# A change to a kernel

A Trainium2 kernel in raw Bass. Each change is traced through the code before it is run; then its result is given, and at the end why.

## The inputs

From the reference program:

~~~python
kernel_name = 'mk_macaron_d1_jaxref_r8_83ef56'
~~~

The reference program's inputs, by name, type and shape:

~~~text
L0_attn_x: float32 [8, 512, 128]
L0_attn_wq: float32 [128, 128]
L0_attn_bq: float32 [128]
L0_attn_wk: float32 [128, 128]
L0_attn_bk: float32 [128]
L0_attn_wv: float32 [128, 128]
L0_attn_bv: float32 [128]
L0_attn_wo: float32 [128, 128]
L0_attn_bo: float32 [128]
L0_attn_gamma: float32 [128]
L0_attn_beta: float32 [128]
L0_ffn_router_w: float32 [64, 128]
L0_ffn_w_gate: float32 [64, 128, 96]
L0_ffn_w_up: float32 [64, 128, 96]
L0_ffn_w_down: float32 [64, 96, 128]
L0_ffn_ws_gate_up: float32 [128, 192]
L0_ffn_ws_down: float32 [96, 128]
~~~

## The kernel

This version passes the check below. Parts that the changes do not touch are left out, as marked.

~~~python
from contextlib import ExitStack
import concourse.bass as bass
from concourse import mybir
F32 = mybir.dt.float32
BF16 = mybir.dt.bfloat16
U32 = mybir.dt.uint32
I32 = mybir.dt.int32
ALU = mybir.AluOpType
ACT = mybir.ActivationFunctionType
X = mybir.AxisListType.X
P = 128
def macaron_kernel(nc, x_in, wq, bq, wk, bk, wv, bv, wo, bo, gamma, beta,
# ... lines 13 to 15 left out
    NT = T // P
    E, _, F = w_gate.shape
# ... lines 18 to 39 left out
    NBUF = 4
# ... lines 41 to 50 left out
    with ExitStack() as ctx:
        def sb(name, shape, dt=F32):
            return ctx.enter_context(nc.sbuf_tensor(name, shape, dt))
        def sem(name):
            return ctx.enter_context(nc.semaphore(name))
        def wait(eng, s, value):
            if isinstance(s, Event):
                s, value = s.sem, value + s.base
            if isinstance(value, int) and value <= 0:
                return
            eng.wait_ge(s, value)
        def wait_each(eng, *waits):
            ready, taken = [], []
            for s, value in waits:
                if isinstance(s, Event):
                    s, value = s.sem, value + s.base
                if not isinstance(value, int):
# ... lines 68 to 165 left out
        num_r = [carve(P) for _ in range(2)]
        den2_r = [carve(P) for _ in range(2)]
        cT_r = [carve(P) for _ in range(2)]
# ... lines 169 to 205 left out
                      exp_recip=NG, weights_ready=NG, keys_transposed=1, list_step=73,
                      slots_transposed=2, indices_ready=2, shared_up_in_psum=NG, shared_up_copied=NG, shared_silu=NG, shared_hidden=NG,
                      shared_out_in_psum=NG, shared_out_copied=NG, shared_added=NG - 3, shared_added_last=3, neg_mean=NG, slotsT_in_psum=NP2 // 2, slotsT_copied=NP2 // 2,
                      gate_up_in_psum=NQ, silu_ready=NQ, hidden_ready=NQ, hiddenT_in_psum=NQ, hiddenT_copied=NQ, y_in_psum=NQ,
                      weights_masked=NQ, weights_picked=NQ,
                      y_weighted=2 * NQ, pairs_matched=2 * NQ, repeats_found=2 * NQ, rows_step=2 * NQ, rows_ready=NQ, sums_in_psum=NQ,
                      sums_copied=NQ, slots_listed=2)
        for i in range(2):
            totals[f"xn_stored{i}"] = totals[f"weights_stored{i}"] = 16 * NG // 2
            totals[f"base_stored{i}"] = 16 * NG // 2
        for i in range(NQ // 2):
            totals[f"lists_loaded{i}"] = 16
        totals["lists_stored"] = 32
        totals["scattered"] = 16 * NP2
        for i in range(NGB):
            totals[f"gathered{i}"] = 16 * NP2 // NGB
        ffn_sems = {name: sem(name) for name in totals}
        class Event:
            def __init__(self, name, p):
                self.sem, self.base = ffn_sems[name], p * totals[name]
        class Ffn:
            def __init__(self, p):
                n = lambda s: Event(s, p)
                self.p = p
                self.tiles = [range(g * GT, (g + 1) * GT) for g in range(NG)]
                if p == 1:
                    self.tiles[-1:] = [range(NT - GT, NT - 1), range(NT - 1, NT)]
                self.parts = len(self.tiles)
                self.stat, self.aggr, self.ve, self.rs = n("stats_done"), n("var_ready"), n("eps_added"), n("rstd_ready")
                self.xn, self.xtp, self.xts = n("xn_ready"), n("xT_in_psum"), n("xT_copied")
                self.lg, self.mx = n("logits_in_psum"), n("neg_max")
                self.top, self.rep, self.key = n("top8_found"), n("top8_marked"), n("keys_ready")
                self.ex, self.es, self.den = n("exp_ready"), n("masked_exp"), n("exp_sum")
                self.rden, self.w = n("exp_recip"), n("weights_ready")
                self.nb = n("neg_mean")
                self.xns = [n(f"xn_stored{i}") for i in range(2)]
                self.ws = [n(f"weights_stored{i}") for i in range(2)]
                self.ktp = n("keys_transposed")
                self.rnd = n("list_step")
                self.slp = n("slots_transposed")
                self.idx = n("indices_ready")
                self.shp, self.shs, self.shh = n("shared_up_in_psum"), n("shared_silu"), n("shared_hidden")
                self.shc = n("shared_up_copied")
                self.sho, self.shy, self.shx = n("shared_out_in_psum"), n("shared_out_copied"), n("shared_added")
                self.shl = n("shared_added_last")
                self.gat = [n(f"gathered{i}") for i in range(NGB)]
                self.gtp, self.gts = n("slotsT_in_psum"), n("slotsT_copied")
                self.gu, self.sil, self.hid = n("gate_up_in_psum"), n("silu_ready"), n("hidden_ready")
                self.htp, self.htc = n("hiddenT_in_psum"), n("hiddenT_copied")
                self.pk1, self.pk = n("weights_masked"), n("weights_picked")
                self.y, self.ys = n("y_in_psum"), n("y_weighted")
                self.eq, self.dup = n("pairs_matched"), n("repeats_found")
                self.rst, self.row = n("rows_step"), n("rows_ready")
                self.sm, self.smc = n("sums_in_psum"), n("sums_copied")
                self.lst, self.lsd = n("slots_listed"), n("lists_stored")
                self.lrow = [n(f"lists_loaded{i}") for i in range(NQ // 2)]
                self.base = [n(f"base_stored{i}") for i in range(2)]
                self.sca = n("scattered")
        ffns = [Ffn(0), Ffn(1)]
        s_watt = sem("att_weights_loaded")
        s_wqk = sem("wqk_permuted")
        s_vini = sem("v_ring_filled")
        s_kini = sem("k_stacks_filled")
        s_kset = sem("stack_rows_set")
        s_xl = [sem(f"x_reloaded{g}") for g in range(NG)]
        a_xc = sem("a_x_centered")
        a_stat, a_aggr, a_ve, a_rs = sem("a_stats"), sem("a_var"), sem("a_eps"), sem("a_rstd")
        a_xn = sem("a_xn_ready")
        a_zb = sem("a_residual_ready")
        a_xb = sem("a_x_plus_beta")
        a_use = sem("a_misc_written")
        a_read = sem("a_misc_read")
        a_part1, a_res1, a_part2, a_parts = sem("a_part1"), sem("a_rest1"), sem("a_part2"), sem("a_parts_ready")
        a_stk = [sem(f"a_stack_loaded{i}") for i in range(NBUF)]
        a_late = sem("a_first_rest_loaded")
        a_mrow = [sem(f"a_max_rows_loaded{i}") for i in range(NBUF)]
        a_S, a_mx = sem("a_scores_in_psum"), sem("a_max_ready")
        a_pst, a_cst = sem("a_parts_stored"), sem("a_ctx_stored")
        a_hi, a_hl = sem("a_max_high"), sem("a_max_split")
        a_ST, a_P, a_PV = sem("a_scoresT_in_psum"), sem("a_exp_ready"), sem("a_pv_done")
        a_cx = sem("a_ctx_copied")
        a_cd = [sem(f"a_ctx_moved{i}") for i in range(2)]
        a_rc, a_ct = sem("a_recip"), sem("a_ctxT_ready")
        a_zs, a_za = sem("a_z_stats"), sem("a_z_var")
        a_zve, a_zrs = sem("a_z_eps"), sem("a_z_rstd")
        a_znm, a_zn = sem("a_z_neg_mean"), sem("a_z_normalised")
        a_fin1, a_fin = sem("a_final_scaled"), sem("a_final_added")
        uses = [("x", 0), ("q", 0), ("v", 0), ("x", 1), ("q", 1), ("v", 1), ("x", 2), ("q", 2), ("v", 2),
                ("x", 3), ("q", 3), ("m", 0)]
        for n in range(NT + 2):
            uses += [u for u in (("x", n + 4), ("m", n + 1), ("q", n + 4), ("v", n + 3), ("o", n - 2))
                     if 0 <= u[1] < NT]
        where = {u: i for i, u in enumerate(uses)}
        def use(kind, t):
            if isinstance(t, int):
                return where[kind, t]
            return 5 * t + (where[kind, 10] - 50)
        def lap(n, r, ring, per):
            return n * (per // ring) + (per - r * (per // ring))
        block = ctx.enter_context(nc.Block())
        @block.sync
        def _(sp):
            for c in range(4):
                part = slice(c * NT // 4, (c + 1) * NT // 4)
                sp.dma_start(x_sb[:, part, :], x_rows.rearrange("(i p) d -> p i d", p=P)[:, part, :]).then_inc(s_x[c], 16)
            sp.dma_start(rw_sb[:], router_w).then_inc(s_wr, 16)
            sp.dma_start(wsgu_sb[:], ws_gate_up).then_inc(s_wsh, 16)
            sp.dma_start(wsd_sb[:], ws_down).then_inc(s_wsh, 16)
            def attention_weights():
                sp.dma_start(wv_sb[:], wv).then_inc(s_watt, 16)
                sp.dma_start(wo_sb[:], wo.rearrange("(j d) n -> d j n", d=HD)).then_inc(s_watt, 16)
                for i, (w, b) in enumerate(((wq, bq), (wk, bk))):
                    sp.dma_start(wqk_raw[:, i * D:(i + 1) * D], w).then_inc(s_watt, 16)
                    sp.dma_start(bqk_sb[:, i:i + 1], b.rearrange("(j d o) -> d j o", d=HD, o=1), allow_slow_non_contiguous=True).then_inc(s_watt, 16)
                for jj in range(4):
                    sp.dma_start(bv_sb[jj * 32:(jj + 1) * 32, :].rearrange("p (k d) -> p k d", k=4),
                                 bv.rearrange("(o k jj d) -> jj o k d", o=1, k=4, jj=4)[jj].to_broadcast([32, 4, HD]))\
                      .then_inc(s_watt, 16)
                for t, b in ((bo_sb, bo), (gamma_sb, gamma), (beta_sb, beta)):
                    sp.dma_start(t[:], b.rearrange("(o c) -> o c", o=1).to_broadcast([P, D])).then_inc(s_watt, 16)
            def expert_weights(c):
                w, t = ((w_gate, wgu_sb[:, :, 0:F]), (w_up, wgu_sb[:, :, F:2 * F]), (w_down, wd_sb))[c // 8]
                part = slice(c % 8 * E // 8, (c % 8 + 1) * E // 8)
                sp.dma_start(t[:, part, :], w.rearrange("e k n -> k e n")[:, part, :]).then_inc(s_wexp, 16)
            def store_weights(f, g, r):
                ts = f.tiles[g]
                wait(sp, f.w, g + 1)
                sp.dma_start(xw_dram[f.p].rearrange("(i p) c -> p i c", p=P)[:, ts.start:ts.stop, D:XW],
                             w_r[r].rearrange("p (i e) -> p i e", i=GT)[:, 0:len(ts), :]).then_inc(f.ws[r].sem, 16)
            def ffn(f):
                def store_w(g, r):
                    store_weights(f, g, r)
                if f.p == 0:
                    for g in range(NG):
                        if g:
                            store_w(g - 1, (g - 1) % 2)
                        expert_weights(2 * g)
                        expert_weights(2 * g + 1)
                    store_w(NG - 1, 1)
                    for c in range(2 * NG, 24):
                        expert_weights(c)
                def store_base(g, r):
                    wait(sp, f.shx if g < NG - 3 else f.shl, g + 1 if g < NG - 3 else g - (NG - 3) + 1)
                    sp.dma_start(acc_dram[f.p][T:2 * T, :].rearrange("(i p) d -> p i d", p=P)[:, bass.ds(g * GT, GT), :],
                                 x_sb[:, bass.ds(g * GT, GT), :]).then_inc(f.base[r].sem, 16)
                def store_list(h):
                    wait(sp, f.lst, h + 1)
                    sp.dma_start(list_dram[f.p][h], slots[0:E, h * HC:(h + 1) * HC]).then_inc(f.lsd.sem, 16)
# ... lines 354 to 384 left out
            def attention():
                def max_rows(t, r):
                    sp.wait_ge(a_read, use("m", t) + 1)
# ... lines 388 to 392 left out
                def queries_load(t, r):
                    parts = parts_dram[r].rearrange("g c (d j) s -> (c d) g (j s)", d=HD)
                    for first, last, row in PAIRS:
                        n = (last - first) * HD
                        if isinstance(t, int) and t == 0 and row >= LR:
# ... lines 398 to 411 left out
                def stack_load(t, r):
                    wait_each(sp, (a_ST, 16 * (t - 3)), (a_pst, 16 * t + 16))
                    queries_load(t, r)
                    if isinstance(t, int) and t == 0:
# ... lines 416 to 420 left out
                def ctx_load(t, r):
                    wait_each(sp, (a_use, use("o", t - 2) + 1 if not isinstance(t, int) or t >= 2 else 0),
                              (a_cst, 16 * t + 16))
                    for k, dst in enumerate((num_r, den2_r)):
# ... lines 425 to 444 left out
                def step(n, r, end=NT):
                    mid = not isinstance(n, int)
# ... lines 447 to 488 left out
        def _(pool):
# ... lines 490 to 532 left out
            def route_weights(f, g, r):
# ... lines 534 to 539 left out
                pool.tensor_tensor(w, e_r[r].rearrange("p (j e) -> p j e", j=GT)[:, 0:n, :], kk, ALU.mult)\
# ... lines 541 to 543 left out
                pool.tensor_tensor(w, w, den_r[r][:, 0:n].unsqueeze(2).to_broadcast([P, n, E]), ALU.mult).then_inc(f.w.sem, 1)
            def ffn(f):
                def shared_mul(g, r):
# ... lines 547 to 549 left out
                    pool.tensor_tensor(shh[r][0:F, :], shs[r][0:F, :], shu[r][0:F, :], ALU.mult).then_inc(f.shh.sem, 1)
# ... lines 551 to 600 left out
                        gather(k)
                if f.p == 1:
                    return
                clear_stacks()
                pool.wait_ge(s_watt, 16 * 13)
                root(0, 1)
                normal(0, 0)
                root(1, GT)
                normal(1, 1)
                residual(0, 0)
                residual(1, 1)
                for t in (2, 3):
                    normal(t, t)
                    residual(t, t)
            def clear_stacks():
                wait(pool, ffns[0].smc, NQ)
                pool.memset(v_all, 1.0).then_inc(s_vini, 1)
                pool.wait_ge(s_vini, 1)
            def center(t, r):
                if t == GT:
                    root(GT, NT)
                normal(t, r)
                residual(t, r)
            def root(first, last):
                nth = {1: 1, GT: 2, NT: 3}[last]
                pool.wait_ge(a_aggr, last)
                pool.tensor_scalar(rstd[:, first:last], mv[:, first:last, 1], LN_EPS, None, ALU.add).then_inc(a_ve, 1)
                pool.wait_ge(a_ve, nth)
                pool.tensor_tensor(rstd[:, first:last], rstd[:, first:last], power[:, first:last], ALU.pow).then_inc(a_rs, 1)
                pool.wait_ge(a_rs, nth)
            def normal(t, r):
                xt = x_sb[:, bass.ds(t, 1), :].rearrange("p a d -> p (a d)")
                wait(pool, a_use, use("x", t - 2) + 1 if not isinstance(t, int) or t >= 2 else 0)
                wait(pool, a_zb, t - 1)
                pool.tensor_tensor(xn_r[r % 2], xt, mv[:, bass.ds(t, 1), 0].to_broadcast([P, D]), ALU.subtract)\
                    .then_inc(a_xc, 1)
                pool.wait_ge(a_xc, t + 1)
                pool.tensor_tensor(xn_r[r % 2], xn_r[r % 2], rstd[:, bass.ds(t, 1)].to_broadcast([P, D]), ALU.mult)\
                    .then_inc(a_xn, 1)
            def residual(t, r):
                xt = x_sb[:, bass.ds(t, 1), :].rearrange("p a d -> p (a d)")
                pool.wait_ge(a_xn, t + 1)
                pool.tensor_tensor(z_sb[:, bass.ds(t * P, P)], xn_r[r % 2], bo_sb[:], ALU.add).then_inc(a_zb, 1)
                pool.tensor_tensor(xt, xt, beta_sb[:], ALU.add).then_inc(a_xb, 1)
            def split(t, r):
                p1, p2, p3 = [part_r[r % 2].rearrange("p (g c s) -> p c g s", g=NH, c=2 * NPART)
                              [:, c:2 * NPART - c:2 * NPART - 1 - 2 * c] for c in range(NPART)]
                qk, res = [b[r % 2].rearrange("p (qk g s) -> p qk g s", qk=2, g=NH) for b in (qk_r, res_r)]
                waits = [(a_read, use("q", t) + 1)]
                if not isinstance(t, int) or t >= 2:
                    waits.append((a_pst, 16 * (t - 1)))
                if t == 2:
                    waits.append((a_parts, 2))
                wait_apart(pool, *waits)
                pool.tensor_copy(p1, qk).then_inc(a_part1, 1)
                pool.wait_ge(a_part1, t + 1)
                pool.tensor_tensor(res, qk, p1, ALU.subtract).then_inc(a_res1, 1)
                wait_apart(pool, (a_res1, t + 1))
                pool.tensor_copy(p2, res).then_inc(a_part2, 1)
                pool.wait_ge(a_part2, t + 1)
                pool.tensor_tensor(p3, res, p2, ALU.subtract).then_inc(a_parts, 1)
            def attention():
                def z_rstd(g):
                    ts = ffns[1].tiles[g]
                    tiles = slice(ts.start, ts.stop)
                    pool.wait_ge(a_za, ts.stop)
                    pool.tensor_scalar(rstdz[:, tiles], mvz[:, tiles, 1], LN_EPS, None, ALU.add).then_inc(a_zve, 1)
                    pool.wait_ge(a_zve, g + 1)
                    pool.tensor_tensor(rstdz[:, tiles], rstdz[:, tiles], power[:, 0:len(ts)], ALU.pow).then_inc(a_zrs, 1)
                def z_gamma(g):
                    ts = ffns[1].tiles[g]
# ... lines 672 to 682 stand in the diff
                    if n >= 5 and n % GT == 1:
                        z_rstd((n - 5) // GT)
                    if n >= 6 and n % GT == 2:
                        z_gamma((n - 6) // GT)
# ... lines 687 to 692 stand in the diff
                route_weights(f, 1, 1)
                token_rstd(f, 6)
                z_rstd(7)
                route_weights(f, 2, 0)
                z_gamma(7)
                route_weights(f, 3, 1)
                token_rstd(f, 7)
                z_rstd(8)
                z_gamma(8)
                route_weights(f, 4, 0)
                token_rstd(f, 8)
                for g in range(5, f.parts):
                    route_weights(f, g, g % 2)
            ffn(ffns[0])
            attention()
            ffn(ffns[1])
        @block.vector
        def _(dve):
            def variance(first, last, stat, aggr):
                for i in range(first, last):
                    wait(dve, stat, i + 1)
                    dve.bn_aggr(mv[:, i, :], stats[:, i, :]).then_inc(aggr.sem if isinstance(aggr, Event) else aggr, 1)
            def token_stats(f, g):
                for i in range(g * GT, (g + 1) * GT):
                    dve.bn_stats(stats[:, i, :], x_sb[:, i, :]).then_inc(f.stat.sem, 1)
                variance(g * GT, (g + 1) * GT, f.stat, f.aggr)
            def v_copy(t, r):
                dve.wait_ge(a_use, use("v", t) + 1)
                wait(dve, a_PV, 4 * (t - 3))
                b = bv_sb[:].rearrange("p (k c) -> p k c", k=4).unsqueeze(1).to_broadcast([P, NH, 4, HD])
                dve.tensor_tensor(v_r[r][:, :, :, 0:HD], bank[7][:, 0:P].rearrange("p (g k c) -> p g k c", g=NH, k=4),
                                  b, ALU.add).then_inc(a_read, 1)
            def split(t, r):
                p1, p2, p3 = [part_r[r % 2].rearrange("p (g c s) -> p c g s", g=NH, c=2 * NPART)
                              [:, c:2 * NPART - c:2 * NPART - 1 - 2 * c] for c in range(NPART)]
                qk, res = [b[r % 2].rearrange("p (qk g s) -> p qk g s", qk=2, g=NH) for b in (qk_r, res_r)]
                dve.wait_ge(a_read, use("q", t) + 1)
                dve.tensor_copy(p1, qk).then_inc(a_part1, 1)
                dve.wait_ge(a_part1, t + 1)
                dve.tensor_tensor(res, qk, p1, ALU.subtract).then_inc(a_res1, 1)
                dve.wait_ge(a_res1, t + 1)
                dve.tensor_copy(p2, res).then_inc(a_part2, 1)
                dve.wait_ge(a_part2, t + 1)
                dve.tensor_tensor(p3, res, p2, ALU.subtract).then_inc(a_parts, 1)
            def neg_mean(f, g):
                tiles = slice(f.tiles[g].start, f.tiles[g].stop)
                wait(dve, f.rs, g + 1)
                dve.scalar_tensor_tensor(out=negm[:, tiles], in0=mv[:, tiles, 0], scalar=-1.0, in1=rstd[:, tiles],
                                         op0=ALU.mult, op1=ALU.mult).then_inc(f.nb.sem, 1)
            def neg_max(f, g, r):
                n = len(f.tiles[g])
                lg = bank[2 + r][:, 0:n * E].rearrange("p (j e) -> p j e", j=n)
                wait(dve, f.lg, g + 1)
                wait(dve, f.ex, g - 1)
                dve.tensor_reduce(m_r[r][:, 0:n], lg, X, ALU.max, negate=True).then_inc(f.mx.sem, 1)
            def top(f, g, r):
                ts = f.tiles[g]
                n = len(ts)
                d = d_r[r].rearrange("p (j e) -> p j e", j=GT)
                e = e_r[r].rearrange("p (j e) -> p j e", j=GT)
                top = top_r[r].rearrange("p (j e) -> p j e", j=GT)
                den = den_r[r][:, 0:n]
                kk = key.rearrange("p (i e) -> p i e", e=E)
                wait(dve, f.ex, g + 1)
                for j in range(n):
                    dve.max(top[:, j, :], e[:, j, :]).then_inc(f.top.sem, 1)
                for j in range(n):
                    wait(dve, f.top, ts[j] + 1)
                    dve.match_replace(d[:, j, :], top[:, j, :], e[:, j, :], 2.0).then_inc(f.rep.sem, 1)
                wait(dve, f.w, g - 1)
                dve.tensor_reduce(den, top[:, 0:n, :], X, ALU.add).then_inc(f.den.sem, 1)
                wait(dve, f.rep, ts.stop)
# ... lines 765 to 767 left out
            def ffn(f):
# ... lines 769 to 814 left out
                def open_blocks(h):
# ... lines 816 to 824 left out
                    for b in range(BT):
                        first = (h * BT + b) * HC
                        dve.scalar_tensor_tensor(out=candidates[:, first:first + HC], in0=block_key[:, part], scalar=float(b),
                                                 in1=block_bit[b][:, part], op0=ALU.subtract, op1=ALU.mult).then_inc(f.rnd.sem, 1)
# ... lines 829 to 832 left out
                def indices(h):
# ... lines 834 to 836 left out
                    link(dve.tensor_scalar(tok_row[:, cols], kc[:, cols], -1.0, float(2 * T), ALU.mult, ALU.add))
# ... lines 838 to 846 left out
                link(dve.scalar_tensor_tensor(out=KT, in0=bank[7][:], scalar=1.0, in1=block_base[:], op0=ALU.min, op1=ALU.mult))
# ... lines 848 to 853 left out
                def match(q):
# ... lines 855 to 858 left out
                    dve.scalar_tensor_tensor(out=same[s3][:, 0:P], in0=cols[:, 0:P], scalar=kc[:, 2 * q:2 * q + 1],
                                             in1=first_of[:, 0:P], op0=ALU.is_equal, op1=ALU.mult).then_inc(f.eq.sem, 1)
                    dve.scalar_tensor_tensor(out=same[s3][:, P:3 * P], in0=cols, scalar=kc[:, 2 * q + 1:2 * q + 2],
                                             in1=first_of[:, P:3 * P], op0=ALU.is_equal, op1=ALU.mult).then_inc(f.eq.sem, 1)
# ... lines 863 to 868 left out
                    dve.scalar_tensor_tensor(out=row, in0=count[r][:], scalar=float(T), in1=tok_row[:, 2 * q:2 * q + 2],
                                             op0=ALU.mult, op1=ALU.max).then_inc(f.rst.sem, 1)
                    wait(dve, f.rst, 2 * q + 1)
                    dve.scalar_tensor_tensor(out=spared, in0=row, scalar=float(2 * T), in1=spare[:],
                                             op0=ALU.is_ge, op1=ALU.mult).then_inc(f.rst.sem, 1)
# ... lines 874 to 876 left out
                def pick(q):
# ... lines 878 to 883 left out
                    dve.tensor_tensor(picked[r][:], given, group_of[:], ALU.mult).then_inc(f.pk1.sem, 1)
                    wait(dve, f.pk1, q + 1)
                    dve.tensor_reduce(pick_r[r][:], picked[r][:], X, ALU.add).then_inc(f.pk.sem, 1)
                def hidden(q):
# ... lines 888 to 890 left out
                    dve.tensor_tensor(hid[r].rearrange("p (j c) -> p j c", j=2), sil[r].rearrange("p (j c) -> p j c", j=2),
                                      bank[2 + r][:, 0:4 * F].rearrange("p (j c) -> p j c", j=2)[:, :, F:2 * F],
                                      ALU.mult).then_inc(f.hid.sem, 1)
# ... lines 894 to 902 left out
                match(0)
                hidden(0)
                pick(0)
                match(1)
                hidden(1)
                pick(1)
                merge_blocks(1)
                for q in range(NQ):
                    if q and q + 1 < NQ:
                        hidden(q + 1)
                    if q == 0:
                        sum_copy(q)
                    if q + 2 < NQ:
                        match(q + 2)
                    if q:
                        sum_copy(q)
                    if q + 2 < NQ:
                        pick(q + 2)
                    if q == 0:
                        open_blocks(1)
                    if q == 1:
                        top_tokens(1)
                    if q == 2:
                        indices(1)
                assert step[0] == totals["list_step"], step[0]
                def next_stats(g, now=False):
                    dve.wait_ge(s_xl[g], 16)
                    for j in range(GT):
                        dve.bn_stats(stats[:, bass.ds(g * GT + j, 1), :].rearrange("p a c -> p (a c)"),
                                     x_sb[:, bass.ds(g * GT + j, 1), :].rearrange("p a d -> p (a d)")).then_inc(a_stat, 1)
                        if now:
                            variance(j, j + 1, a_stat, a_aggr)
                if f.p == 1:
                    return
                for i in range(NBUF):
                    dve.memset(k_st[i][3 * P // 4:P, :].bitcast(F32), MINUS_ONES).then_inc(s_kset, 1)
                    dve.memset(q_st[i][CR:ER, QC // 2:QC], 0.0).then_inc(s_kset, 1)
                dve.wait_ge(s_kset, 2 * NBUF)
                for i in range(NBUF):
                    ins = dve.memset(k_st[i][CR:ER, 0:QC // 2], 0.0)
                ins.then_inc(s_kini, 1)
                dve.wait_ge(s_watt, 16 * 13)
                for i in range(2):
                    dve.tensor_copy(wqk_sb[:, i * D:(i + 1) * D].rearrange("k (d j) -> k d j", d=HD),
                                    wqk_raw[:, i * D:(i + 1) * D].rearrange("k (j d) -> k d j", d=HD)).then_inc(s_wqk, 1)
                next_stats(0, True)
                next_stats(1)
                next_stats(2)
                dve.wait_ge(s_vini, 1)
                split(0, 0)
                v_copy(0, 0)
                next_stats(3)
                next_stats(4)
                split(1, 1)
                v_copy(1, 1)
                for g in range(5, NG):
                    next_stats(g)
            def attention():
                variance(GT, NT, a_stat, a_aggr)
                def row_max(t, r, p):
                    dve.wait_ge(a_S, 8 * t + (p + 1))
                    src = psum[:, (p % 2) * 1024:(p % 2) * 1024 + 1024].rearrange("p (a k) -> p a k", a=2)
                    dve.tensor_reduce(mx_r[r % 2][:, p:p + 9:8], src, X, ALU.max).then_inc(a_mx, 1)
                def max_high(t, r):
                    dve.wait_ge(a_mx, 8 * t + 8)
                    dve.tensor_copy(mhl_r[r % 2][:, 0:4 * NH], mx_r[r % 2]).then_inc(a_hi, 1)
                def max_low(t, r):
                    dve.wait_ge(a_hi, t + 1)
                    dve.tensor_tensor(mhl_r[r % 2][:, 4 * NH:8 * NH], mx_r[r % 2], mhl_r[r % 2][:, 0:4 * NH],
                                      ALU.subtract).then_inc(a_hl, 1)
# ... lines 973 to 980 stand in the diff
                    dve.wait_ge(a_zb, t + 1)
                    z = z_sb[:, bass.ds(t * P, P)]
                    dve.tensor_tensor(z, bank[7][:, 0:P], z, ALU.add).then_inc(a_read, 1)
                def z_stats(t):
                    dve.wait_ge(a_read, use("o", t) + 1)
                    dve.bn_stats(statz[:, bass.ds(t, 1), :].rearrange("p a c -> p (a c)"),
                                 z_sb[:, bass.ds(t * P, P)]).then_inc(a_zs, 1)
                for p in range(8):
                    row_max(0, 0, p)
                    if p == 3:
                        v_copy(2, 2)
                max_high(0, 0)
                max_low(0, 0)
                for p in range(8):
                    row_max(1, 1, p)
                max_high(1, 1)
                max_low(1, 1)
                def z_var(g):
                    for t in ffns[1].tiles[g]:
                        dve.wait_ge(a_zs, t + 1)
                        dve.bn_aggr(mvz[:, t, :], statz[:, t, :]).then_inc(a_za, 1)
                def z_neg_mean(g):
                    ts = ffns[1].tiles[g]
                    tiles = slice(ts.start, ts.stop)
                    dve.wait_ge(a_zrs, g + 1)
                    dve.scalar_tensor_tensor(out=negm[:, tiles], in0=mvz[:, tiles, 0], scalar=-1.0, in1=rstdz[:, tiles],
                                             op0=ALU.mult, op1=ALU.mult).then_inc(a_znm, 1)
                def x_add(g):
                    ts = ffns[1].tiles[g]
                    z = z_sb[:, ts.start * P:ts.stop * P].rearrange("p (i d) -> p i d", d=P)
                    xs = x_sb[:, ts.start:ts.stop, :]
                    dve.wait_ge(a_xb, ts.stop)
                    dve.wait_ge(a_fin1, g + 1)
                    dve.tensor_tensor(xs, xs, z, ALU.add).then_inc(a_fin, 1)
                def x_stats(g, first=0, last=GT):
                    dve.wait_ge(a_fin, g + 1)
                    for i in ffns[1].tiles[g][first:last]:
                        dve.bn_stats(stats[:, i, :], x_sb[:, i, :]).then_inc(ffns[1].stat.sem, 1)
                def x_var(g):
                    ts = ffns[1].tiles[g]
                    variance(ts.start, ts.stop, ffns[1].stat, ffns[1].aggr)
                def xT_copy(g):
                    f = ffns[1]
                    wait(dve, f.xtp, g + 1)
                    wait(dve, f.xns[g % 2], 16 * (g // 2 + 1))
                    dve.tensor_copy(xT_all[:, g * GT * P:(g + 1) * GT * P], bank[g % 2][:]).then_inc(f.xts.sem, 1)
                def scored(g):
                    neg_max(ffns[1], g, g % 2)
                def routed(g):
                    top(ffns[1], g, g % 2)
                for n in range(NT):
                    r = n % NBUF
                    at = lambda k: (r + k) % NBUF
                    for p in range(8):
                        if n + 2 < NT:
                            row_max(n + 2, at(2), p)
                        if p == 0 and n >= 6 and n % GT == 2:
                            z_var((n - 6) // GT)
                        if p == 1 and n >= 8 and n % GT == 0:
                            neg_mean(ffns[1], (n - 8) // GT)
                        if p == 2 and n >= 2:
                            ctx_div(n - 2, at(-2))
                        if p == 3 and n >= 6 and n % GT == 2:
                            z_neg_mean((n - 6) // GT)
                        if p == 3 and n >= 7 and n % GT == 3:
                            x_add((n - 7) // GT)
                        if p == 4 and n + 3 < NT:
                            v_copy(n + 3, at(3))
                        if p in (5, 6) and n >= 7 and n % GT == 3:
                            x_stats((n - 7) // GT, 2 * (p - 5), 2 * (p - 4))
                        if p == 6 and n >= 2:
# ... lines 1052 to 1108 left out
        def _(act):
# ... lines 1110 to 1199 left out
            def attention():
                def xT_copy(t, r):
                    act.wait_ge(a_use, use("x", t) + 1)
                    act.activation(xTt_r[r % 2], bank[7][:, 0:P], ACT.Copy).then_inc(a_read, 1)
                def qk_copy(t, r):
                    act.wait_ge(a_use, use("q", t) + 1)
# ... lines 1206 to 1210 left out
                def max_copy(t, r):
                    act.wait_ge(a_use, use("m", t) + 1)
                    if not isinstance(t, int) or t >= 2:
                        act.wait_ge(a_mrow[(r - 2) % NBUF], lap(t - 2, (r - 2) % NBUF, NBUF, 16))
                    act.activation(mT_r[r % 2], bank[7][0:32, 0:P // 2].bitcast(BF16), ACT.Copy).then_inc(a_read, 1)
                def ctx_copy(t, r):
                    act.wait_ge(a_PV, 4 * t + 4)
                    if not isinstance(t, int) or t >= 2:
# ... lines 1219 to 1306 left out
        def _(pe):
# ... lines 1308 to 1411 left out
                    wait(pe, f.htc, q)
                    for j in range(2):
                        ins = pe.transpose(bank[4][0:F, j * P:(j + 1) * P], hid[r][:, j * F:(j + 1) * F], ident[:])
                    ins.then_inc(f.htp.sem, 1)
                def down_e(q):
                    r = q % 2
                    wait(pe, f.htc, q + 1)
                    wait(pe, f.ys, 2 * q)
                    for j in range(2):
                        for i in range(EG):
                            e = q % (NQ // 2) * 2 * EG + j * EG + i
                            ins = pe.matmul(bank[1][i * HC:(i + 1) * HC, j * D:(j + 1) * D],
                                            hT[r][0:F, j * P + i * HC:j * P + (i + 1) * HC], wd_sb[:, e, :],
                                            start=True, stop=True, tile_position=(0, i * HC))
                    ins.then_inc(f.y.sem, 1)
                def sums(q):
                    r = q % 2
                    a, b = same[q % 3][:, 0:P], same[q % 3][:, P:3 * P]
                    wait(pe, f.eq, 2 * q + 2)
                    wait(pe, f.ys, 2 * q + 2)
                    wait(pe, f.smc, q)
                    pe.matmul(bank[6][:, 0:D], a, y_r[r][:, 0:D], start=True, stop=False)
                    pe.matmul(bank[6][:, 0:D], b[:, 0:P], y_r[r][:, D:2 * D], start=False, stop=True)
                    pe.matmul(bank[6][:, D:2 * D], b[:, P:2 * P], y_r[r][:, D:2 * D], start=True, stop=True)\
                      .then_inc(f.sm.sem, 1)
                wait(pe, f.shc, NG)
                slots_t(0)
                gate_up(0)
                slots_t(1)
                wait(pe, f.shy, NG)
                hidden_t(0)
                for q in range(NQ):
                    if q + 1 < NQ:
                        gate_up(q + 1)
                    down_e(q)
                    if q == 2:
                        places(1)
                    if q + 2 < NQ:
                        slots_t(q + 2)
                    if q + 1 < NQ:
                        hidden_t(q + 1)
                    sums(q)
            pe.wait_ge(s_cst, 2)
            pe.wait_ge(s_wr, 16)
            pe.transpose(bank[7][:, 0:E], rw_sb[:], ident[0:E, 0:E]).then_inc(s_rwp, 1)
            def attention():
                def misc(kind, t):
                    i = use(kind, t)
                    wait(pe, a_read, i)
                def xT(t, r):
                    pe.wait_ge(a_xn, t + 1)
                    misc("x", t)
                    pe.transpose(bank[7][:, 0:P], xn_r[r % 2], ident[:]).then_inc(a_use, 1)
                def qk(t, r):
                    misc("q", t)
                    for i in range(2):
                        ins = pe.matmul(bank[7][:, i * P:(i + 1) * P], wqk_sb[:, i * D:(i + 1) * D], xTt_r[r % 2],
                                        start=True, stop=True)
                    ins.then_inc(a_use, 1)
                def v(t, r):
                    misc("v", t)
                    for g in range(NH):
                        for jj in range(4):
                            ins = pe.matmul(bank[7][jj * 32:(jj + 1) * 32, g * 32:(g + 1) * 32],
                                            xTt_r[r % 2][:, g * HS:(g + 1) * HS],
                                            wv_sb[:].rearrange("e (k jj d) -> e jj k d", k=4, jj=4)[:, jj, :, :],
                                            start=True, stop=True, tile_position=(0, jj * 32))
                    ins.then_inc(a_use, 1)
                def maxT(t, r):
                    pe.wait_ge(a_hl, t + 1)
                    misc("m", t)
                    pe.transpose(bank[7][0:32, 0:P // 2].bitcast(BF16), mhl_r[r % 2], identb[:]).then_inc(a_use, 1)
                def proj(t, r):
                    pe.wait_ge(a_ct, t + 1)
                    misc("o", t)
                    pe.matmul(bank[7][:, 0:D], cT_r[r % 2], wo_sb[:], start=True, stop=True).then_inc(a_use, 1)
                def scores(t, r, p):
                    g, qt = p // 4, p % 4
                    if p == 0:
                        pe.wait_ge(a_stk[r], lap(t, r, NBUF, 16 * 16) - (16 * 4 if r == 0 else 0))
                    wait(pe, a_mx, 8 * t + (p - 1))
                    low, high = slice(0, LR), slice(CR, ER)
                    cols = slice(qt * P, (qt + 1) * P)
                    pe.matmul(bank[2 * p % 4][:, :], heads(q_st[r], low, g)[:, cols], heads(k_st[r], low, g),
                              start=True, stop=True, tile_position=(0, 0))
                    pe.matmul(bank[2 * p % 4 + 1][:, :], heads(q_st[r], high, g)[:, cols], heads(k_st[r], high, g + 2),
                              start=True, stop=True, tile_position=(CR, 0)).then_inc(a_S, 1)
                def scores_t(t, r, tau):
                    kt, g = tau // 4, tau % 4
                    if tau == 0:
                        pe.wait_ge(a_mrow[r], lap(t, r, NBUF, 16))
                    if tau == 0 and isinstance(t, int) and t == 0:
                        pe.wait_ge(a_late, 16 * 4)
                    wait(pe, a_P, 16 * t + (tau - 1))
                    rows = slice(0, MR + 2)
                    keys = heads(k_st[r], rows, g)[:, kt * P:(kt + 1) * P]
                    pe.matmul(bank[4 + tau % 2][:, :], keys, heads(q_st[r], rows, g), start=True, stop=True)\
                      .then_inc(a_ST, 1)
                def pv(t, r, kt):
                    pe.wait_ge(a_P, 16 * t + (4 * kt + 4))
                    if kt == 0:
                        wait(pe, a_cx, t)
                        pe.wait_ge(a_read, use("v", t) + 1)
                    for g in range(NH):
                        ins = pe.matmul(bank[6][32 * g:32 * g + 32, :], v_r[r][:, g, kt, :], p_r[(4 * kt + g) % NPB],
                                        start=(kt == 0), stop=(kt == 3), tile_position=(0, 32 * g))
                    ins.then_inc(a_PV, 1)
                def step(n, r, end=NT):
                    mid = not isinstance(n, int)
                    at = lambda k: (r + k) % NBUF
                    for tau in range(16):
                        if tau == 0 and (mid or n + 4 < end):
                            xT(n + 4, r)
                        if tau == 6 and (mid or n + 4 < end):
                            qk(n + 4, r)
                        if tau == 10 and (mid or n + 3 < end):
                            v(n + 3, at(3))
                        if tau == 14 and (mid or n >= 2):
                            proj(n - 2, at(-2))
                        if not mid and n == NT - 2 and tau == 2:
                            pe.wait_ge(a_mx, 8 * NT)
                            transposes(ffns[1], 0, 0)
                        if not mid and (n, tau) in ((NT - 2, 10), (NT - 1, 2), (NT - 1, 10)):
                            g = 2 * (n - (NT - 2)) + tau // 8
                            transposes(ffns[1], g, g % 2)
                            logits(ffns[1], g - 1, (g - 1) % 2)
                        scores_t(n, r, tau)
                        if tau == 3 and (mid or n + 1 < end):
                            maxT(n + 1, at(1))
                        if tau == 3 and (mid or n >= 1):
                            pv(n - 1, at(-1), 3)
                        if tau % 4 == 3 and tau > 3:
                            pv(n, r, tau // 4 - 1)
                        if tau % 4 == 1 and (mid or n + 2 < end):
                            scores(n + 2, at(2), tau // 2)
                            scores(n + 2, at(2), tau // 2 + 1)
                pe.wait_ge(s_wqk, 2)
                wait(pe, ffns[0].smc, NQ)
                def prep(t):
                    xT(t, t)
                    qk(t, t)
                    if t < 3:
                        v(t, t)
                for t in range(2):
                    prep(t)
                for p in range(8):
                    if p == 1:
# ... lines 1559 to 1614 left out
~~~

## The check

Each version is built for the chip and then run in the instruction-level simulator with its race detector on. The run must end, and the outputs must be finite and agree with the reference within bounds. A version can fail by a data race, a semaphore race, a deadlock, NaN or inf, wrong values, a read of memory that it has not written, or a refusal by the build. The simulator fills memory that was never written with NaN and refuses most reads of bytes that still belong to an earlier tile. The race detector takes semaphore waits and drains, with what follows from them, as order. Queue order serves between TensorE's matmuls and transposes, except in the row-tile case below; on another engine it does not order a compute instruction's write after an earlier compute instruction's read, whatever the distance. It also counts as data races, when nothing orders them, two engines on one PSUM bank and 32-partition quadrant, reads included; two matmuls from different row tiles of one tiling mode into one bank and quadrant; and two Pool instructions in which different Q7 cores both read or both write the same 16 partitions, the cores being counted from each operand's start partition. A wait on an engine's compute instruction covers its earlier compute instructions. Most reads of SBUF or PSUM bytes last written under another tensor's name are refused, padding included.

## Change 1, to the kernel above

~~~diff
--- before.py
+++ after.py
@@ -672,11 +672,17 @@
                     z = z_sb[:, ts.start * P:ts.stop * P].rearrange("p (i d) -> p i d", d=P)
                     pool.wait_ge(a_zn, ts.stop)
                     pool.tensor_tensor(z, z, gamma_sb[:].unsqueeze(1).to_broadcast([P, len(ts), P]), ALU.mult).then_inc(a_fin1, 1)
+                def context(t, r):
+                    pool.wait_ge(a_rc, t + 1)
+                    wait(pool, a_use, use("o", t - 2) + 1 if not isinstance(t, int) or t >= 2 else 0)
+                    pool.tensor_tensor(cT_r[r % 2], num_r[r % 2], den2_r[r % 2], ALU.mult).then_inc(a_ct, 1)
                 split(2, 2)
                 split(3, 3)
                 center(GT, 0)
                 for t in range(GT, NT):
                     n = t - 4
+                    if n >= 2:
+                        context(n - 2, (n - 2) % NBUF)
                     split(t, t % NBUF)
                     if t + 1 < NT:
                         center(t + 1, (t + 1) % NBUF)
@@ -687,6 +693,8 @@
                     if n >= 7 and n % GT == 3:
                         token_rstd(ffns[1], (n - 7) // GT)
                 f = ffns[1]
+                for t in range(NT - 6, NT - 2):
+                    context(t, t % NBUF)
                 z_rstd(6)
                 z_gamma(6)
                 route_weights(f, 0, 0)
@@ -973,8 +981,10 @@
                 def ctx_div(t, r):
                     dve.wait_ge(a_cd[r % 2], lap(t, r % 2, 2, 16 * 2))
                     dve.reciprocal(den2_r[r % 2], den2_r[r % 2]).then_inc(a_rc, 1)
+                    if t < NT - 2:
+                        return
                     dve.wait_ge(a_rc, t + 1)
-                    wait(dve, a_use, use("o", t - 2) + 1 if not isinstance(t, int) or t >= 2 else 0)
+                    wait(dve, a_use, use("o", t - 2) + 1)
                     dve.tensor_tensor(cT_r[r % 2], num_r[r % 2], den2_r[r % 2], ALU.mult).then_inc(a_ct, 1)
                 def z_add(t):
                     dve.wait_ge(a_use, use("o", t) + 1)
~~~

### Trace

1. The diff, hunk by hunk.
   - Hunk 1 adds a Pool function `context(t, r)`. It waits on `a_rc` and `a_use`, multiplies `num_r` by `den2_r` into `cT_r`, and increments `a_ct`. It is called as `context(n - 2, ...)` at the head of each loop trip with n >= 2.
   - Hunk 2 adds, after the loop and before `z_rstd(6)`, `for t in range(NT - 6, NT - 2): context(t, t % NBUF)`.
   - Hunk 3 makes Vector's `ctx_div` return after the reciprocal for t < NT - 2, and simplifies the `a_use` wait for the two remaining tiles.

2. Sizes. `bank[g % 2][:]` is copied into `GT * P` columns and one bank holds 512 fp32, so GT = 4. The Pool tail names `z_rstd(6)`, `z_rstd(7)`, `z_rstd(8)`, and `ffns[1]` has NG + 1 groups, so NG = 8 and NT = 32.

3. Coverage of tiles. The Pool loop has t = 4..31, so n = 0..27. Contexts start at n = 2 with tile 0, a middle trip n = 14 does tile 12, and n = 27 does tile 25. The added tail does 26, 27, 28, 29. Vector keeps 30 and 31. Each tile is multiplied once.

4. Operands. `num_r`, `den2_r` and `cT_r` come from `carve` and are 128 columns each. `num_r` and `den2_r` are DMA targets in `ctx_load`, so they are not in PSUM, which by the Trainium skill's PSUM page DMA cannot reach. `cT_r` is the stationary operand of the projection. An ordinary tensor_tensor multiply by Pool is legal here.

5. Is the data ordered? Pool waits `a_rc >= t + 1`; that reciprocal itself waited for both loads in `a_cd`, so both operands are covered. Overwriting `cT_r[t % 2]` waits on the projection of t - 2. The next load into the slot waits `a_use, use("o", t - 2) + 1`, and `proj` waits `a_ct`, so it follows Pool's read. These accesses close.

6. Can `a_ct` be met by the wrong increment where Pool hands over to Vector? Among the projections, `ctx_div(30)` itself waits only for projection 28, and that does not show Pool's tile 29 complete. If `z_add(29)` precedes `ctx_div(30)` on Vector, that orders them; the body of `if p == 6 and n >= 2:` and the Vector tail are left out. This stays open as a possible semaphore race.

7. Does the loop placement block anything? Take n = 5. `context(3)` needs Vector's step 5 at p = 2. In the same Pool trip, `z_rstd(0)` comes later and waits `a_za >= 4`, produced by `z_var(0)` at Vector step 6, p = 0. That needs statistics of tile 3, hence projection 3, hence `context(3)`, already at the head of the trip. At n = 6, `context(4)` needs Vector step 6, p = 2, and `z_gamma(0)` needs `z_neg_mean(0)` at p = 3; `z_rstd(0)` was issued in trip 5. No cycle appears on the printed lines of the loop.

8. Does the tail block anything? In-loop `z_rstd((n - 5) // GT)` runs for n = 5, 9, ..., 25, giving groups 0..5, so `a_zrs` reaches 6. Group 6 is the literal `z_rstd(6)` after the four new contexts.

   Vector meets `if p == 3 and n >= 6 and n % GT == 2: z_neg_mean((n - 6) // GT)`. At n = 30 this is group 6, and it begins `dve.wait_ge(a_zrs, g + 1)`, that is `a_zrs >= 7`.

   What has Vector given `a_rc` by then? `ctx_div(n - 2)` runs at p = 2: at n = 28 tile 26, at n = 29 tile 27, at n = 30 tile 28. So `a_rc` stands at 29. Tile 29 is at n = 31, p = 2, behind the blocked wait.

   Pool's tail: `context(26)`, `context(27)`, `context(28)` can get `a_rc` of 27, 28, 29. `context(29)` waits `a_rc >= 30`. That is Vector's step 31. Pool thus stands before `z_rstd(6)`, and Vector stands before `ctx_div(29)`.

9. Could another instruction release either wait? The only printed increment of `a_zrs` is the pow in Pool's `z_rstd`, and of `a_rc` the reciprocal in Vector's `ctx_div`. Both engines run their streams in order, and a wait holds what follows it. Before the change Pool went from the loop directly to `z_rstd(6)`, whose `a_za >= 28` comes from `z_var(6)` at Vector step 30, p = 0, ahead of the p = 3 wait. The cycle is created by the new tail order.

10. Weighing. The cycle between `context(29)` on Pool and `z_neg_mean(6)` on Vector does not depend on timing: every schedule reaches it. The handover question of step 6 concerns tile 30, which Vector never reaches. The forecast is that the run will stop with Pool waiting for `a_rc` 30 and Vector waiting for `a_zrs` 7.

Verdict before the run: it deadlocks (chance of passing: 3 in 100).

### Result

The version deadlocked.

~~~text
DeadlockException: Deadlock detected!
simulate(): machine quiescent with 28 timeline(s) still parked — deadlock:
  Core 0: DVE waits for PL, PL waits for DVE.
  The program has branches, so an instruction said to be still to come may never run.
  Core 0: DVE is stuck at I-4922 (TensorScalarPtr, kernel.py:1016): a_z_rstd (Sem249) is 6 and must be >= 7. PL I-2354 (TensorTensor, kernel.py:669) would 
~~~

## Trying a fix

Step 8 found this. Vector's `a_z_rstd` wait, 6 where 7 is needed, is `z_neg_mean(6)`; the Pool part of the message is cut. Tile 29 must follow `z_rstd(6)`, yet precede `z_gamma(6)`, preserving the order of `ctx_div(29)` and `x_add(6)`. Tiles 26 to 28 may stay.

~~~diff
--- before.py
+++ after.py
@@ -694,7 +694,8 @@
                         token_rstd(ffns[1], (n - 7) // GT)
                 f = ffns[1]
-                for t in range(NT - 6, NT - 2):
+                for t in range(NT - 6, NT - 3):
                     context(t, t % NBUF)
                 z_rstd(6)
+                context(NT - 3, (NT - 3) % NBUF)
                 z_gamma(6)
                 route_weights(f, 0, 0)
~~~

`context(28)` needs `a_rc` 29, given at step 30 before `z_neg_mean(6)`. `z_rstd(6)` then frees Vector, whose `ctx_div(29)` at step 31 precedes its wait for `z_gamma(6)` in `x_add(6)`. No count changes. The remaining risk is the `a_ct` handover at tile 30, where the Vector lines that place `ctx_div(30)` are left out. A pass is likely. Chance of passing: 88 in 100.

The patched version passed the check.

The pass confirms that `context(NT - 3)` behind `z_rstd(6)` ends the deadlock and that the shared `a_ct` passes at tile 30; it was not run on a chip. The patch cures the fault and keeps Pool's tiles 0 to 29. "yet precede `z_gamma(6)`" is not forced by the order of `ctx_div(29)` and `x_add(6)`: `ctx_div(29)` already stands before `x_add(6)`. The lines that raise `a_zn`, on which `z_gamma(6)` waits, are left out. `z_gamma(6)` now waits behind tile 29.

## Why change 1 failed

The deciding rule is that a wait holds everything later in its engine's stream, so two waits that each need an increment behind the other never end. Before the change Vector did its own multiplies, and no Pool wait on a reciprocal stood ahead of the group's reciprocal root.

A chip would hang as well: the Trainium skill's page on debugging hangs lists an unsatisfiable set of semaphore waits as a cause.

The trace in hindsight. Step 8 decided it, and step 9 rightly showed that the old order lacked the cycle. Step 6 rested on left-out Vector lines and left open whether Vector's tile 30 could raise `a_ct` before Pool's tile 29. The failing run stopped too early to settle that; the patched version keeps the shared count and passed, so the check found no race there. The left-out lines likely place `ctx_div(30)` behind `x_add(6)`, whose wait for `z_gamma(6)` orders it. Step 7's finding of no cycle in the loop fits both runs.

To carry over. When work moves to another in-order engine, line up both streams, in the loop and at the tail, and check that no added wait needs, directly or through further engines, an increment that is issued only after a wait on something placed behind the added one.
